# A change to a kernel

A Trainium2 kernel in raw Bass. Each change is traced through the code before it is run; then its result is given, and at the end why.

## The inputs

From the reference program:

~~~python
kernel_name = 'mk_gnn_preln_d4_gnn_r8_d9ea29'
~~~

The reference program's inputs, by name, type and shape:

~~~text
x: float32 [12500, 64]
src: int32 [200000]
dst: int32 [200000]
edge_attr_8: float32 [200000, 8]
L0_gnn_pp_W1: float32 [64, 64]
L0_gnn_pp_b1: float32 [64]
L0_gnn_pp_W2: float32 [64, 64]
L0_gnn_pp_b2: float32 [64]
L0_gnn_pi_W1: float32 [128, 64]
L0_gnn_pi_b1: float32 [64]
L0_gnn_pi_W2: float32 [64, 64]
L0_gnn_pi_b2: float32 [64]
L0_gnn_pi_W3: float32 [64, 512]
L0_gnn_ii_W1: float32 [64, 64]
L0_gnn_ii_b1: float32 [64]
L0_gnn_ii_W2: float32 [64, 64]
L0_gnn_ii_b2: float32 [64]
L1_gnn_W1: float32 [64, 64]
L1_gnn_W2: float32 [64, 64]
L1_gnn_W3: float32 [64, 64]
L3_gnn_eps: float32 []
L3_gnn_W1: float32 [64, 64]
L3_gnn_b1: float32 [64]
L3_gnn_W2: float32 [64, 64]
L3_gnn_b2: float32 [64]
~~~

## The kernel

This version passes the check below. Parts that the changes do not touch are left out, as marked.

~~~python
import numpy as np
import concourse.bass as bass
from concourse import mybir
from contextlib import ExitStack
F32 = mybir.dt.float32
F16 = mybir.dt.float16
F8 = mybir.dt.float8e4
I32 = mybir.dt.int32
U8 = mybir.dt.uint8
ALU = mybir.AluOpType
ACT = mybir.ActivationFunctionType
AX = mybir.AxisListType
P = 128
D = 64
NB = 8
N_NODES = 12500
N_EDGES = 200000
# ... lines 18 to 21 left out
GT = TILES // GROUPS
GC = GT * P
BANKS = 4
BC = GC // BANKS
LO = 2048.0
UC = 64
# ... lines 28 to 33 left out
XT = 7
BD = 5
UB = -(-UC // BD)
BLOCKS = UNITS * UB
BQ = -(-BLOCKS // P)
FAR = 1 << 14
W = 64
ET = 8
HT = ET // 2
EG = ET * P
EH = EG // 2
STEPS = 98
EGROUPS = 2 * STEPS
ETILES = EGROUPS * ET
EP = ETILES * P
# ... lines 49 to 52 left out
ROWS = -(-N_EDGES // P) + 1
# ... lines 54 to 56 left out
    def __init__(self, eng, sem, start=0):
        self.eng, self.sem, self.start, self.n = eng, sem, start, 0
# ... lines 59 to 69 left out
    ch(nc.vector.tensor_reduce(out=s1, in_=x, op=ALU.add, axis=AX.X))
    ch(nc.vector.tensor_scalar(mean, s1, -1.0 / D, None, ALU.mult))
    ch(nc.vector.tensor_tensor(xc, x, mean.unsqueeze(2).to_broadcast(wide), ALU.add))
    ch(nc.vector.scalar_tensor_tensor(out=sq, in0=xc, scalar=1.0 / D, in1=xc, op0=ALU.mult, op1=ALU.mult))
# ... lines 74 to 78 left out
def split(nc, ch, v, table, tmp):
    ch(nc.vector.tensor_copy(table[:, :, 0:D], v))
    ch(nc.vector.tensor_tensor(tmp, v, table[:, :, 0:D], ALU.subtract))
    return nc.vector.tensor_scalar(table[:, :, D:2 * D], tmp, LO, None, ALU.mult)
def build(nc, w, out):
    x = w["x"]
    A = nc.dram_tensor("counts", (A_BYTES,), U8, kind="Internal").ap()
# ... lines 86 to 95 stand in the diff
        T = {}
        T["x"] = sb("x_sb", [P, TILES, D], F32)
        T["ident"] = sb("ident", [P, P], F32)
        T["M"] = sb("M_sb", [P, 4, D], F32)
        T["iib1"] = sb("iib1", [P, D], F32)
        T["eps"] = sb("eps", [P, 1], F32)
        T["deg"] = sb("deg", [P, TILES], F32)
        T["iota_w"] = sb("iota_w", [P, P], F32)
        T["group_base"] = sb("group_base", [P, GROUPS], F32)
        with ExitStack() as edge:
            esb = lambda n, s, d: edge.enter_context(nc.sbuf_tensor(n, s, d))
# ... lines 107 to 109 left out
            T["lane"] = esb("lane", [P, BQ * P + UB], F16)
            T["iota_n"] = esb("iota_n", [P, TILES * BD], F16)
# ... lines 112 to 127 stand in the diff
        sem = lambda n: c.enter_context(nc.semaphore(n))
        x_sb, ident = T["x"], T["ident"]
# ... lines 130 to 134 left out
        dT = sb("dT", [P, ETILES], I32)
# ... lines 136 to 141 left out
        iota_i = sb("iota_i", [P, P + 1 + BQ], I32)
        parity = sb("parity", [P, 1], I32)
        iota_c = sb("iota_c", [P, TILES * BD], I32)
        iota_p = sb("iota_p", [P, 1], F32)
# ... lines 146 to 150 left out
        near, far = sb("near", [P, BQ, P], F32), sb("far", [P, BQ, P], F32)
# ... lines 152 to 155 left out
        uv = sb("uv", [P, GT, 2, 2, 2, D], F16)
# ... lines 157 to 161 left out
        pib2 = sb("pib2", [D + 1, D], F32)
        Cab = sb("Cab", [D + 1, 2 * D], F32)
# ... lines 164 to 173 stand in the diff
        rows = pairs.rearrange("(r n) -> r n", n=2 * P)
        records = pairs.rearrange("(r n) -> r n", n=2)
        blk = c.enter_context(nc.Block())
        @blk.sync
        def _(sp):
            sp.dma_start(dT[:, :], w["dstT"]).then_inc(S["dT"], 16)
            sp.dma_start(targets, w["dst_seq"][EG:2 * EG + EP + EG].rearrange("(p h e) -> p h e", h=4, e=EH)).then_inc(S["targets"], 16)
            for r, t in ((w["src_row"], sA), (w["dst_row"], dA)):
# ... lines 182 to 187 stand in the diff
            sp.wait_ge(S["zrow"], 1)
            sp.dma_start(Ud[NP:NP + W, :], T["id_lo"][0:W, :].bitcast(F16).unsqueeze(1).to_broadcast([W, 2, P])).then_inc(S["st"], 16)
            sp.wait_ge(S["local"], 1)
            sp.dma_start(dst_local.rearrange("(p h e) -> p h e", h=4, e=EH), local).then_inc(S["kept"], 16)
            with sp.Fori(0, GROUPS) as g:
                sp.wait_ge(S["low"], 4 * g + 4)
# ... lines 194 to 199 stand in the diff
            sp.dma_start(irregular, fault_row[:, :]).then_inc(S["st"], 16)
            sp.wait_ge(S["st"], 16 * (2 * GROUPS + 2))
        @blk.gpsimd
        def _(pool):
# ... lines 204 to 209 stand in the diff
            pool.wait_ge(S["id0"], 1)
            pool.affine_select(out=ident[:, :], in_=ident[:, :], compare_op=ALU.not_equal, fill=1.0,
                               base=0, pattern=[[-1, P]], channel_multiplier=1).then_inc(S["ident"], 1)
# ... lines 213 to 219 left out
        def _(act):
            loads = [(ppW1[:, :], w["pp_W1"]), (ppW2[:, :], w["pp_W2"]), (piW2[:, :], w["pi_W2"]), (iiW1[:, :], w["ii_W1"]),
                     (piW1T[:, 0, 0:D], w["pi_W1T"][:, 0:D]), (piW1T[:, 1, 0:D], w["pi_W1T"][:, D:2 * D]), (piW1T[:, 1, D:D + 1], w["pi_b1"]),
                     (W3T[:, :, :], w["pi_W3T"]), (ppb1[:, :], w["pp_b1"]), (ppb2[:, :], w["pp_b2"]),
                     (pib2[D:D + 1, :], w["pi_b2"].rearrange("d a -> a d")), (T["iib1"][:, :], w["ii_b1"].to_broadcast([P, D]))]
# ... lines 225 to 230 stand in the diff
            cols = [512, 512, 512, GC - 3 * 512]
            act.wait_ge(S["eps"], 1)
            with act.Fori(0, GROUPS) as g:
                act.wait_ge(S["var"], g + 1)
                nc.scalar.activation(small[:, 2, :], small[:, 2, :], ACT.Sqrt, bias=T["eps"][:, :]).then_inc(S["root"], 1)
# ... lines 236 to 252 left out
            for i in range(2 * BQ // 4):
                act.wait_ge(S["turned"], i + 1)
                to = T["cell"] if i < BQ // 4 else T["lane"]
# ... lines 256 to 258 left out
        def _(dve):
# ... lines 260 to 270 left out
            nc.vector.memset(T["bias_ones"][:, :], 0.0)
            nc.vector.memset(T["plan"][:, ETILES:ETILES + ET], 0)
# ... lines 273 to 279 stand in the diff
            ch(nc.vector.tensor_scalar(parity[:, :], iota_i[:, P:P + 1], 1, None, ALU.bitwise_and))
# ... lines 281 to 292 stand in the diff
            dve.wait_ge(S["local"], 1)
            nc.vector.tensor_copy(base_row[:, :], dT[0:1, :]).then_inc(S["base"], 1)
            dve.wait_ge(S["basebc"], 1)
# ... lines 296 to 302 left out
            base = samples[:, :].rearrange("p (g t) -> p g t", t=HT)[:, :, 0]
# ... lines 304 to 316 left out
            for s in range(1, REACH + 1):
                ch(nc.vector.tensor_tensor(t1[:, 0:near_by], t2[:, 0:near_by], t2[:, s:s + near_by], ALU.bitwise_xor))
                ch(nc.vector.scalar_tensor_tensor(out=pairs_seen[:, 0:near_by], in0=t1[:, 0:near_by], scalar=0.0, in1=pairs_seen[:, 0:near_by], op0=ALU.is_equal, op1=ALU.add))
# ... lines 320 to 325 stand in the diff
            ch(nc.vector.tensor_tensor(near[:, :, :], ends[:, :, :, 1], start_of, ALU.is_lt))
            ch(nc.vector.tensor_reduce(out=found[:, :], in_=near[:, :, :], op=ALU.add, axis=AX.X))
            nc.vector.scalar_tensor_tensor(out=at[:, :], in0=row_of[:, :], scalar=float(P), in1=found[:, :], op0=ALU.mult, op1=ALU.add).then_inc(S["rec_at"], 1)
            dve.wait_ge(S["wtsdone"], 1)
            nc.vector.tensor_tensor(Cab[D:D + 1, D:2 * D], Cab[D:D + 1, D:2 * D], pib2[D:D + 1, :], ALU.add).then_inc(S["cab"], 1)
# ... lines 331 to 336 left out
            ch(nc.vector.tensor_copy(T["bias_rows"][0:1, 0, :], T["iib1"][0:1, :]))
            ch(nc.vector.tensor_tensor(T["iib1"][0:1, :], T["iib1"][0:1, :], T["bias_rows"][0:1, 0, :], ALU.subtract))
            ch(nc.vector.tensor_scalar(T["bias_rows"][32:33, 0, :], T["iib1"][0:1, :], LO, None, ALU.mult))
            for i in range(0, 33, 32):
                ch(nc.vector.tensor_copy(T["bias_rows"][i:i + 1, 1:ET, :], T["bias_rows"][i:i + 1, 0, :].unsqueeze(1).to_broadcast([1, ET - 1, D])))
# ... lines 342 to 348 left out
                    nc.vector.tensor_tensor(rest[:, ks, :, :], v, uv[:, ks, :, 0, 0, :], ALU.subtract).then_inc(S["tb_lo"], 1)
# ... lines 350 to 352 left out
                    nc.vector.tensor_scalar(uv[:, ks, 1, 1, :, :], rest[:, ks, 1, :].unsqueeze(2).to_broadcast(twice), LO, None, ALU.mult).then_inc(S["low"], 1)
# ... lines 354 to 378 left out
        def _(pe):
            mm = nc.tensor.matmul
# ... lines 381 to 398 left out
                pe.sem_inc(S["passed"], 1)
# ... lines 400 to 406 left out
                    pe.sem_inc(S["passed"], 1)
# ... lines 408 to 410 left out
                    pe.sem_inc(S["passed"], 1)
# ... lines 412 to 415 left out
                        pe.sem_inc(S["passed"], 1)
# ... lines 417 to 429 left out
                last.then_inc(S["turned"], 1)
            pe.wait_ge(S["faults"], 1)
# ... lines 432 to 445 stand in the diff
        from_node = two(sb, "from_node", [P, EG], F16)
        to_node = two(sb, "to_node", [P, ET, W], F32)
        gathered = two(sb, "gathered", [P, ET, 2, 2 * D], F16)
        msg = two(sb, "msg", [P, ET, D + 1], F32)
        lane_hot = two(sb, "lane_hot", [P, UB, P], F16)
# ... lines 451 to 462 stand in the diff
        target = sb("target", [P, ET], I32)
# ... lines 464 to 471 stand in the diff
            with eng.If(flag < 1):
                regular(eng)
# ... lines 474 to 482 stand in the diff
        taken_out = lambda g, i: 2 + UB * g + (i + 1)
        @blk.sync
        def _(sp):
# ... lines 486 to 492 stand in the diff
                        sp.dma_start(window[q][:, h, :], Ud.rearrange("n (s d) -> (n s) d", s=2)[bass.ds(bases[h] * 2, 2 * W), :]).then_inc(S[f"placed{q}"], 16)
                    load_basis(sp, g, basis[q], S[f"loaded{q}"])
# ... lines 495 to 497 left out
                    sp.sem_inc(S["passed"], 1)
# ... lines 499 to 506 left out
                    keep(t, 1)
                load(2 * STEPS + 1, STEPS, 1)
# ... lines 509 to 520 stand in the diff
                    sp.sem_inc(S["passed"], 1)
                    at = messages[bass.ds(g * EG, EG), :].rearrange("(t p) d -> p t d", p=P)
                    sp.dma_start(at, msg[0][:, :, :]).then_inc(V["stored"], 16)
                sp.wait_ge(V["stored"], 16 * EGROUPS)
# ... lines 525 to 528 left out
                        sp.sem_inc(S["passed"], 1)
# ... lines 530 to 534 left out
        def _(pool):
# ... lines 536 to 545 left out
            def general(pool):
                with pool.Fori(0, EGROUPS) as g:
                    pool.wait_ge(V["u"], 2 * g)
                    pool.sem_inc(S["passed"], 1)
# ... lines 550 to 552 left out
                    pool.sem_inc(S["passed"], 1)
                    for end, nodes in enumerate((Us, Ud)):
                        for i in range(ET):
                            pool.indirect_dma_start(gathered[end][:, i, :, :].rearrange("p s d -> p (s d)"), None, nodes, bass.IndirectOffsetOnAxis(ap=ends[:, end, i:i + 1], axis=0)).then_inc(V["rows"], 16)
                pool.wait_ge(V["rows"], 32 * ET * EGROUPS)
            choose(pool, regular, general)
# ... lines 559 to 565 stand in the diff
                        if i == 0:
                            act.wait_ge(S[f"kept{q}"], 16 * t)
                        n = min(BD, UC - BD * i)
                        act.wait_ge(S["counted"], multiplied(g, i))
# ... lines 570 to 587 stand in the diff
            def regular(dve):
# ... lines 589 to 598 stand in the diff
                    dve.wait_ge(S[f"u{q}"], 2 * t)
                    nc.vector.tensor_scalar(from_node[q][:, :], dst_all[q][:, :], T["row_node"][:, :], T["row_scale"][:, :], ALU.is_equal, ALU.mult).then_inc(S[f"from{q}"], 1)
                def place_to(t, q):
                    g = 2 * t + q
                    dve.wait_ge(S["summed"], g)
                    places = T["dloc"][:, bass.ds(g * ET, ET)].unsqueeze(2).to_broadcast([P, ET, W])
                    nc.vector.tensor_tensor(to_node[q][:, :, :], ps_iota[:, 0:W].unsqueeze(1).to_broadcast([P, ET, W]), places, ALU.is_equal).then_inc(S[f"to{q}"], 1)
                def place_lanes(t, q):
# ... lines 607 to 624 stand in the diff
                        dve.wait_ge(S["summed"], g + 1)
                        dve.wait_ge(S["added"], 2 * g + h)
                        there = aggT[:, bass.ds(bases[h], W)]
                        nc.vector.tensor_tensor(there, there, ps_w[0:D + 1, h, :], ALU.add).then_inc(S["added"], 1)
                place_from(0, 0)
# ... lines 630 to 660 stand in the diff
                with dve.Fori(0, GROUPS) as group:
                    with dve.Fori(0, EGROUPS) as g:
                        n = group * EGROUPS + g
                        dve.wait_ge(V["back"], 32 * n + 32)
# ... lines 665 to 670 left out
                            nc.vector.tensor_scalar(hot[i % 2], places[:, :], place[:, i:i + 1], None, ALU.is_equal).then_inc(V["hot"], 1)
                    for b in range(BANKS):
                        dve.wait_ge(V["used"], ET * EGROUPS * (group + 1))
                        nc.vector.tensor_copy(aggT[:, bass.ds(group * GC + b * BC, BC)], banks[b][0:D + 1, 0:BC]).then_inc(V["taken"], 1)
            choose(dve, regular, general)
        @blk.tensor
        def _(pe):
            mm = nc.tensor.matmul
            def regular(pe):
                pe.wait_ge(S["init"], 1)
                pe.sem_inc(S["m_done"], 4)
                pe.sem_inc(S["counted"], UB)
                def count(g, q, blocks):
                    for i in blocks:
                        if i == 0:
                            pe.wait_ge(S["lanes"], g + 1)
                        pe.wait_ge(S["cells"], written(g, i))
                        pe.wait_ge(S["emptied"], taken_out(g, i) - 2)
                        pe.sem_inc(S["passed"], 1)
                        mm(ps_c[(UB * q + i) % 2][:, 0:TILES * BD], lane_hot[q][:, i, :], cell_hot[i][:, :], start=True, stop=True).then_inc(S["counted"], 1)
                def sum_half(q, n, before, h):
# ... lines 692 to 695 left out
                        pe.sem_inc(S["passed"], 1)
                    for i in range(HT * h, HT * h + HT):
                        last = mm(ps_w[0:D + 1, h, :], msg[q][:, i, :], to_node[q][:, i, :], start=(i % HT == 0), stop=(i % HT == HT - 1))
                    if h:
                        last.then_inc(S["summed"], 1)
                def join(t, q, h):
# ... lines 702 to 739 stand in the diff
            def general(pe):
                pe.wait_ge(V["dve"], 1)
# ... lines 742 to 762 stand in the diff
                    pe.wait_ge(V["back"], 32 * n + 32)
                    for i in range(ET):
                        pe.wait_ge(V["hot"], ET * n + i + 1)
                        pe.sem_inc(S["passed"], 1)
# ... lines 767 to 776 left out
def after_edges(nc, T, x, w):
    with ExitStack() as c:
        sb = lambda n, s, d: c.enter_context(nc.sbuf_tensor(n, s, d))
        sem = lambda n: c.enter_context(nc.semaphore(n))
# ... lines 781 to 784 left out
        S = {n: sem("f_" + n) for n in "w0 w x0 x used read passed".split()}
# ... lines 786 to 822 left out
def dense(nc, T, A_units, w, out, G):
    with ExitStack() as c:
        sb = lambda n, s, d: c.enter_context(nc.sbuf_tensor(n, s, d))
        sem = lambda n: c.enter_context(nc.semaphore(n))
        x_sb, ident, deg = T["x"], T["ident"], T["deg"]
# ... lines 828 to 844 left out
        S = {n: sem("d_" + n) for n in "w w0 wready deg1 deg2 dve var root input a_free staged tp tp_out sums agg_out post read hidden hidden_out passed".split()}
        a_in = [sem(f"d_a_in{i}") for i in range(SLOTS)]
        ends = sb("ends_d", [P, 2, XT], I32)
        place = sb("place_d", [P, XT], F32)
        places = sb("places_d", [P, GC], F16)
        rows = sb("rows_d", [P, XT, D], F32)
        ring_bytes = ring[:, :, :, :, :].rearrange("p s u k c -> p (s u k c)")
        hot = [ring_bytes[:, 2 * GC * i:2 * GC * (i + 1)].bitcast(F16) for i in range(XT)]
        V = {n: sem("g_" + n) for n in "table ends rows known gathered placed hot used".split()}
# ... lines 854 to 885 left out
                            sp.sem_inc(S["passed"], 1)
# ... lines 887 to 891 left out
                    sp.sem_inc(S["passed"], 1)
# ... lines 893 to 904 left out
                    pool.sem_inc(S["passed"], 1)
# ... lines 906 to 913 left out
                pool.sem_inc(S["passed"], 1)
                pool.dma_reset()
                pool.sem_clear(V["rows"])
                pool.sem_clear(V["ends"])
# ... lines 918 to 926 left out
                    pool.sem_inc(S["passed"], 1)
        @blk.scalar
        def _(act):
# ... lines 930 to 932 left out
            def root(n):
# ... lines 934 to 962 left out
        def _(dve):
# ... lines 964 to 969 left out
            nc.vector.tensor_scalar(IHL[D:P, :], ident[D:P, D:P], 1.0 / LO, None, ALU.mult).then_inc(S["w0"], 1)
# ... lines 971 to 986 left out
                dve.sem_inc(S["passed"], 1)
                ch(centre_and_scale(nc, ch, x_sb[:, at, :], xc[:, :, :], sq[:, :, :], small, to, S["var"], S["root"], n))
            for k in range(GT):
                nc.vector.tensor_scalar(places[:, k * P:(k + 1) * P], T["iota_w"][:, :], float(k * P), None, ALU.add).then_inc(V["placed"], 1)
# ... lines 991 to 999 left out
                        nc.vector.tensor_scalar(hot[i], places[:, :], place[:, i:i + 1], None, ALU.is_equal).then_inc(V["hot"], 1)
# ... lines 1001 to 1006 left out
                        dve.sem_inc(S["passed"], 1)
# ... lines 1008 to 1019 left out
            for n, kind in enumerate(KINDS):
                to = table[(n + 1) % 2]
# ... lines 1022 to 1066 left out
        def _(pe):
            mm = nc.tensor.matmul
# ... lines 1069 to 1074 left out
                pe.sem_inc(S["passed"], 1)
# ... lines 1076 to 1085 left out
                    pe.sem_inc(S["passed"], 1)
# ... lines 1087 to 1098 left out
                pe.sem_inc(S["passed"], 1)
# ... lines 1100 to 1109 left out
                pe.sem_inc(S["passed"], 1)
# ... lines 1111 to 1120 left out
                    pe.sem_inc(S["passed"], 1)
# ... lines 1122 to 1164 left out
                    pe.sem_inc(S["passed"], 1)
# ... lines 1166 to 1168 left out
    after = (P - 1) * SPAN + KW - N_EDGES
# ... lines 1170 to 1172 left out
def edge_pairs(src, dst):
    pad = ROWS * P - N_EDGES
    pairs = np.stack([np.concatenate([src, np.zeros(pad, np.int32)]), np.concatenate([dst, np.full(pad, FAR, np.int32)])], axis=1)
    return np.ascontiguousarray(pairs.reshape(-1)).astype(np.int32)
def lay_out(x, src, dst, edge_attr_8, **w):
    flat = np.ascontiguousarray
    pad = EP - N_EDGES
    src_row, dst_row = padded_edges(src, dst)
    tiles = lambda a, v: flat(np.concatenate([a, np.full(pad, v, np.int32)]).reshape(ETILES, P).T)
    return {
# ... lines 1183 to 1189 stand in the diff
        "pi_b1": w["L0_gnn_pi_b1"].reshape(D, 1), "pi_W2": w["L0_gnn_pi_W2"], "pi_b2": w["L0_gnn_pi_b2"].reshape(D, 1),
        "pi_W3T": flat(w["L0_gnn_pi_W3"].reshape(D, D, NB).transpose(1, 2, 0)),
# ... lines 1192 to 1207 left out
~~~

## The check

Each version is built for the chip and then run in the instruction-level simulator with its race detector on. The run must end, and the outputs must be finite and agree with the reference within bounds. A version can fail by a data race, a semaphore race, a deadlock, NaN or inf, wrong values, a read of memory that it has not written, or a refusal by the build. The simulator fills memory that was never written with NaN and refuses most reads of bytes that still belong to an earlier tile.

## Change 1, to the kernel above

~~~diff
--- before.py
+++ after.py
@@ -86,10 +86,11 @@
     Us = nc.dram_tensor("u_source", (NP, 4 * D), F16, kind="Internal").ap()
     Ud = nc.dram_tensor("u_target", (NP + W, 4 * D), F16, kind="Internal").ap()
     dst_local = nc.dram_tensor("dst_local", (EP + 2 * EG,), F16, kind="Internal").ap()
+    basis16 = nc.dram_tensor("basis_halves", (2 * NB, EP + 2 * EG), F16, kind="Internal").ap()
     messages = nc.dram_tensor("messages", (EP, D + 1), F32, kind="Internal").ap()
     rows16 = nc.dram_tensor("feature_rows", (NP, D), F32, kind="Internal").ap()
     irregular = nc.dram_tensor("irregular", (1, 1), I32, kind="Internal").ap()
-    G = {"messages": messages, "rows": rows16, "irregular": irregular, "src": w["srcT"], "dst": w["dstT"], "dst_local": dst_local}
+    G = {"messages": messages, "rows": rows16, "irregular": irregular, "src": w["srcT"], "dst": w["dstT"], "dst_local": dst_local, "basis16": basis16}
     A_units = A.rearrange("(u p k c) -> u p k c", u=UNITS, p=P, k=TILES)
     with ExitStack() as ctx:
         sb = lambda n, s, d: ctx.enter_context(nc.sbuf_tensor(n, s, d))
@@ -112,16 +113,17 @@
             T["id_hi"] = esb("id_hi", [P, P], F16)
             T["id_lo"] = esb("id_lo", [P, P], F16)
             T["bases"] = esb("bases", [1, 2 * EGROUPS + 6], I32)
+            T["pick"] = esb("pick", [2 * NB, 4, P], F16)
             T["row_node"] = esb("row_node", [P, 1], F32)
             T["row_scale"] = esb("row_scale", [P, 1], F32)
             T["bias_rows"] = esb("bias_rows", [33, ET, D], F16)
             T["bias_ones"] = esb("bias_ones", [33, P], F16)
-            prepare(nc, T, x, w, Us, Ud, dst_local, irregular)
+            prepare(nc, T, x, w, Us, Ud, dst_local, basis16, irregular)
             T["aggT"] = esb("aggT", [D + 1, NP + W], F32)
             edges(nc, T, A_units, Us, Ud, w, G)
             after_edges(nc, T, x, w)
         dense(nc, T, A_units, w, out, G)
-def prepare(nc, T, x, w, Us, Ud, dst_local, irregular):
+def prepare(nc, T, x, w, Us, Ud, dst_local, basis16, irregular):
     with ExitStack() as c:
         sb = lambda n, s, d: c.enter_context(nc.sbuf_tensor(n, s, d))
         ps = lambda n, s: c.enter_context(nc.psum_tensor(n, s, F32))
@@ -164,10 +166,19 @@
         DP = (EP + 2 * EG) // (4 * EH)
         targets = rec[0:DP, :, :].rearrange("p q n -> p (q n)")[:, 0:4 * EH].rearrange("p (h e) -> p h e", h=4)
         local = far[0:DP, :, :].rearrange("p q n -> p (q n)")[:, 0:2 * EH].bitcast(F16).rearrange("p (h e) -> p h e", h=4)
+        BP = 8
+        BW = NB * (EP + 2 * EG) // P // BP
+        early = uv[:, :, :, :, :, :].rearrange("p k s h t d -> p (k s h t d)").bitcast(F32)
+        bas = [early[:, i * BW:(i + 1) * BW] for i in range(2)]
+        bas16 = [sb("bas16", [P, 2, BW], F16)[:, :, :], near[:, :, :].rearrange("p q e -> p (q e)").bitcast(F16)[:, 0:2 * BW].rearrange("p (h n) -> p h n", h=2)]
+        pick_i = sb("pick_i", [2 * NB, 4, 2, D], I32)
+        pick_b, pick_s = sb("pick_b", [2 * NB, 1], F32), sb("pick_s", [2 * NB, 1], F32)
+        basis_rows = w["basisT"].rearrange("b (s n) -> (b s) n", s=P // NB)
+        half_rows = basis16.rearrange("(h b) (s n) -> h (b s) n", h=2, s=P // NB)
         psA = ps("psA", [P, 4, 512])
         psB = ps("psB", [P, 4, 512])
         S = {n: sem("p_" + n) for n in (
-            "x keys srcT dT targets local kept zrow w w0 iotas id0 ident dve wts wtsdone cab base basebc h_ready tp tp_ev z1 z1_ev z2 z2_ev tb tb_ev tb_lo low st xinit var root eps "
+            "x keys srcT dT bas0 bas1 bas_hi bas_rest bas_lo bas_out0 bas_out1 targets local kept zrow w w0 iotas id0 ident dve wts wtsdone cab base basebc h_ready tp tp_ev z1 z1_ev z2 z2_ev tb tb_ev tb_lo low st xinit var root eps "
             "chunk_at chunk rec_at rec cell lane turned turned_ev faults faultsum fault_out passed".split())}
         n_weights = 12
         pairs = w["pairs"]
@@ -182,6 +193,16 @@
                 lap = bass.AP(tensor=r.tensor, offset=r.offset, ap=[[SPAN, P], [1, KW]])
                 sp.dma_start(t[:, :], lap).then_inc(S["keys"], 16)
             sp.dma_start(x_sb[:, 0:TILES - 1, :], x[0:(TILES - 1) * P, :].rearrange("(k p) d -> p k d", p=P)).then_inc(S["x"], 16)
+            def basis_in(i):
+                sp.dma_start(bas[i % 2], basis_rows[:, i * BW:(i + 1) * BW]).then_inc(S[f"bas{i % 2}"], 16)
+            for i in range(2):
+                basis_in(i)
+            for i in range(BP):
+                sp.wait_ge(S["bas_lo"], i + 1)
+                for h in range(2):
+                    sp.dma_start(half_rows[h, :, i * BW:(i + 1) * BW], bas16[i % 2][:, h, :]).then_inc(S[f"bas_out{i % 2}"], 16)
+                if i + 2 < BP:
+                    basis_in(i + 2)
             sp.wait_ge(S["xinit"], 1)
             sp.dma_start(x_sb[0:TAIL, TILES - 1, :], x[(TILES - 1) * P:N_NODES, :]).then_inc(S["x"], 16)
             sp.dma_start(T["plan"][:, 0:ETILES], w["srcT"]).then_inc(S["srcT"], 16)
@@ -194,6 +215,8 @@
                 sp.dma_start(Us.rearrange("(k p) d -> p k d", p=P)[:, bass.ds(g * GT, GT), :], uv[:, :, 0, :, :, :].rearrange("p k s h d -> p k (s h d)")).then_inc(S["st"], 16)
                 sp.dma_start(Ud[0:NP, :].rearrange("(k p) d -> p k d", p=P)[:, bass.ds(g * GT, GT), :], uv[:, :, 1, :, :, :].rearrange("p k s h d -> p k (s h d)")).then_inc(S["st"], 16)
             sp.wait_ge(S["kept"], 16)
+            for i in range(2):
+                sp.wait_ge(S[f"bas_out{i}"], 16 * BP)
             sp.wait_ge(S["st"], 16 * (2 * GROUPS + 1))
             sp.wait_ge(S["srcT"], 16)
             sp.wait_ge(S["fault_out"], 1)
@@ -204,6 +227,7 @@
             nc.gpsimd.iota(iota_i[:, 0:P], pattern=[[1, P]], base=0, channel_multiplier=0).then_inc(S["iotas"], 1)
             nc.gpsimd.iota(iota_i[:, P:P + 1], pattern=[[0, 1]], base=0, channel_multiplier=1).then_inc(S["iotas"], 1)
             nc.gpsimd.iota(iota_i[:, P + 1:P + 1 + BQ], pattern=[[P, BQ]], base=0, channel_multiplier=1).then_inc(S["iotas"], 1)
+            nc.gpsimd.iota(pick_i[:, :, :, :], pattern=[[2, 4], [1, 2], [0, D]], base=0, channel_multiplier=0).then_inc(S["iotas"], 1)
             nc.gpsimd.iota(iota_c[:, :], pattern=[[1, TILES * BD]], base=0, channel_multiplier=0).then_inc(S["iotas"], 1)
             nc.gpsimd.memset(x_sb[:, TILES - 1, :], 0.0).then_inc(S["xinit"], 1)
             nc.gpsimd.memset(ident[:, :], 0.0).then_inc(S["id0"], 1)
@@ -225,6 +249,13 @@
             assert len(loads) == n_weights
             for t, a in loads:
                 act.dma_start(t, a).then_inc(S["w"], 16)
+            for i in range(BP):
+                act.wait_ge(S[f"bas{i % 2}"], 16 * (i // 2 + 1))
+                if i >= 2:
+                    act.wait_ge(S[f"bas_out{i % 2}"], 32 * (i // 2))
+                nc.scalar.copy(bas16[i % 2][:, 0, :], bas[i % 2]).then_inc(S["bas_hi"], 1)
+                act.wait_ge(S["bas_rest"], i + 1)
+                nc.scalar.activation(bas16[i % 2][:, 1, :], bas[i % 2], ACT.Copy, scale=LO).then_inc(S["bas_lo"], 1)
             act.wait_ge(S["wts"], 1)
             nc.scalar.copy(Cab[:, :], psA[0:D + 1, 0, 0:2 * D])
             nc.scalar.copy(T["M"][:, :, :], psA[:, 2, 0:4 * D].rearrange("p (c m) -> p c m", c=4)).then_inc(S["wtsdone"], 1)
@@ -273,7 +304,7 @@
             nc.vector.memset(T["lane"][:, BQ * P:BQ * P + UB], -1.0)
             nc.vector.memset(T["cell"][:, BQ * P:BQ * P + UB], -1.0)
             nc.vector.memset(faults[:, 6:7], 1.0)
-            dve.wait_ge(S["iotas"], 4)
+            dve.wait_ge(S["iotas"], 5)
             nc.vector.tensor_copy(T["iota_w"][:, :], iota_i[:, 0:P])
             nc.vector.tensor_copy(T["iota_n"][:, :], iota_c[:, :])
             nc.vector.tensor_copy(iota_p[:, :], iota_i[:, P:P + 1])
@@ -281,12 +312,20 @@
             ch(nc.vector.tensor_scalar(T["row_scale"][:, :], parity[:, :], 1.0 / LO - 1.0, 1.0, ALU.mult, ALU.add))
             ch(nc.vector.tensor_scalar(parity[:, :], iota_i[:, P:P + 1], 1, None, ALU.logical_shift_right))
             ch(nc.vector.tensor_copy(T["row_node"][:, :], parity[:, :]))
+            ch(nc.vector.tensor_scalar(parity[0:2 * NB, :], iota_i[0:2 * NB, P:P + 1], NB - 1, None, ALU.bitwise_and))
+            ch(nc.vector.tensor_copy(pick_b[:, :], parity[0:2 * NB, :]))
+            ch(nc.vector.tensor_scalar(pick_s[:, :], iota_p[0:2 * NB, :], NB - 0.5, 1.0 / LO - 1.0, ALU.is_gt, ALU.mult))
+            ch(nc.vector.tensor_scalar(pick_s[:, :], pick_s[:, :], 1.0, None, ALU.add))
+            nc.vector.tensor_scalar(T["pick"][:, :, :].rearrange("r k p -> r (k p)"), pick_i[:, :, :, :].rearrange("r k h d -> r (k h d)"), pick_b[:, :], pick_s[:, :], ALU.is_equal, ALU.mult)
             nc.vector.memset(T["bias_ones"][0:1, :], 1.0)
             nc.vector.memset(T["bias_ones"][32:33, :], 1.0 / LO)
             ch(nc.vector.tensor_copy(block_f[:, :], iota_i[:, P + 1:P + 1 + BQ]))
             ch(nc.vector.tensor_scalar(unit_i[:, :], block_f[:, :], 5042.0, None, ALU.mult))
             ch(nc.vector.tensor_scalar(unit_i[:, :], unit_i[:, :], 16, None, ALU.logical_shift_right))
             ch(nc.vector.scalar_tensor_tensor(out=first[:, :], in0=block_f[:, :], scalar=float(BD), in1=unit_i[:, :], op0=ALU.mult, op1=ALU.subtract))
+            for i in range(BP):
+                dve.wait_ge(S["bas_hi"], i + 1)
+                nc.vector.tensor_tensor(bas[i % 2], bas[i % 2], bas16[i % 2][:, 0, :], ALU.subtract).then_inc(S["bas_rest"], 1)
             dve.wait_ge(S["targets"], 16)
             nc.vector.tensor_tensor(local, targets, targets[:, :, 0].unsqueeze(2).to_broadcast([DP, 4, EH]), ALU.subtract).then_inc(S["local"], 1)
             dve.wait_ge(S["dT"], 16)
@@ -320,6 +359,7 @@
             ch(nc.vector.tensor_reduce(out=faults[:, 2:3], in_=pairs_seen[:, 0:near_by], op=ALU.add, axis=AX.X))
             ch(nc.vector.tensor_scalar(faults[:, 2:3], faults[:, 2:3], 8.5, None, ALU.is_gt))
             dve.wait_ge(S["chunk"], 16 * BQ)
+            dve.wait_ge(S["bas_out1"], 16 * BP)
             lines = [P, BQ, P]
             ends = rec[:, :, :].rearrange("p q (e h) -> p q e h", h=2)
             start_of = first[:, :].unsqueeze(2).to_broadcast(lines)
@@ -432,14 +472,15 @@
             pe.wait_ge(S["turned_ev"], 2 * BQ // 4)
             mm(psB[0:1, 3, 0:1], faults[:, 5:6], faults[:, 6:7], start=True, stop=True).then_inc(S["faultsum"], 1)
 def edges(nc, T, A_units, Us, Ud, w, G):
-    dst_seq, basisT = w["dst_seq"], w["basisT"]
+    dst_seq, basis16 = w["dst_seq"], G["basis16"]
     with ExitStack() as c:
         sb = lambda n, s, d: c.enter_context(nc.sbuf_tensor(n, s, d))
         ps = lambda n, s: c.enter_context(nc.psum_tensor(n, s, F32))
         sem = lambda n: c.enter_context(nc.semaphore(n))
         two = lambda f, n, *a: [f(f"{n}{q}", *a) for q in range(2)]
         spare = T["x"][:, :, :].rearrange("p k d -> p (k d)")
-        basis = [sb("basis", [P, 4, EG], F32), spare[:, 0:4 * EG].rearrange("p (b e) -> p b e", b=4)]
+        basis = two(sb, "basis", [2 * NB, EG], F16)
+        u = [sb(f"u{i}", [P, 512], F32) for i in range(4)]
         z = [sb(f"z{i}", [P, 4, 512], F32) for i in range(3)] + [spare[:, 4 * EG:4 * EG + 2048].rearrange("p (b e) -> p b e", b=4)]
         dst_all = two(sb, "dst_all", [P, EG], F16)
         window = two(sb, "window", [P, 2, 2 * D], F16)
@@ -451,12 +492,14 @@
         cell_hot = [sb(f"cell_hot{i}", [P, TILES * BD], F16) for i in range(UB)]
         unit = two(sb, "unit", [P, TILES, UC], F8)
         ps_u = two(ps, "ps_u", [P, 512])
-        ps_m = two(ps, "ps_m", [P, ET, D])
-        ps_w = ps("ps_w", [P, 2, W])
-        ps_iota = ps("ps_iota", [P, P])
+        ps_b = two(ps, "ps_b", [P, 512])
+        ps_m = ps("ps_m", [P, ET, D])
+        ps_wi = ps("ps_wi", [P, 512])
+        ps_w = ps_wi[:, 0:2 * W].rearrange("p (h n) -> p h n", h=2)
+        ps_iota = ps_wi[:, 2 * W:2 * W + P]
         ps_c = two(ps, "ps_c", [P, 512])
         aggT = T["aggT"]
-        S = {n: sem("e_" + n) for n in ("init iota from0 from1 to0 to1 loaded0 loaded1 placed0 placed1 rows0 rows1 u0 u1 z_done m_done tanh0 tanh1 summed added "
+        S = {n: sem("e_" + n) for n in ("init iota from0 from1 to0 to1 loaded0 loaded1 placed0 placed1 rows0 rows1 u0 u1 u_out z_done m_done copied tanh0 tanh1 summed added "
                                         "lanes cells counted emptied kept0 kept1 passed").split()}
         messages = G["messages"]
         ends = sb("ends", [P, 2, ET], I32)
@@ -464,8 +507,8 @@
         place = sb("place", [P, ET], F32)
         places = spare[:, 0:GC]
         hot = [t[:, :, :].rearrange("p b e -> p (b e)")[:, 0:GC] for t in z[0:2]]
-        banks = [t[:, :] for t in ps_u] + [t[:, :, :].rearrange("p t d -> p (t d)") for t in ps_m]
-        V = {n: sem("v_" + n) for n in "dve basis ends rows u z m tanh stored back placed hot used taken".split()}
+        banks = [t[:, :] for t in (*ps_u, *ps_b)]
+        V = {n: sem("v_" + n) for n in "dve basis ends rows u u_out copied z m tanh stored back placed hot used taken".split()}
         blk = c.enter_context(nc.Block())
         def choose(eng, regular, general):
             flag = eng.value_load(G["irregular"], min_val=0, max_val=1)
@@ -474,9 +517,7 @@
             with eng.Else():
                 general(eng)
         def load_basis(eng, g, to, signal):
-            for h in range(2):
-                rows = basisT[bass.ds(2 * g + h, 1), :].to_broadcast([D, 4 * EG])
-                eng.dma_start(to[h * D:(h + 1) * D, :, :].rearrange("p b e -> p (b e)"), rows).then_inc(signal, 16)
+            eng.dma_start(to[:, :], basis16[:, bass.ds(g * EG, EG)]).then_inc(signal, 16)
         base_of = lambda eng, g, h: eng.value_load(T["bases"][0:1, bass.ds(2 * g + 2 + h, 1)], min_val=0, max_val=N_NODES)
         written = lambda g, i: UB * g + (i + 1)
         multiplied = lambda g, i: UB + UB * g + (i + 1)
@@ -486,7 +527,7 @@
             def regular(sp):
                 def load(g, t, q):
                     bases = [base_of(sp, g, h) for h in range(2)]
-                    sp.wait_ge(S["z_done"], 4 * t + 2 * q)
+                    sp.wait_ge(S["z_done"], 16 * t + 8 * q + 8)
                     sp.sem_inc(S["passed"], 1)
                     sp.dma_start(dst_all[q][:, :], G["dst_local"][bass.ds(g * EG, EG)].unsqueeze(0).to_broadcast([P, EG])).then_inc(S[f"placed{q}"], 16)
                     for h in range(2):
@@ -509,12 +550,12 @@
                 for q in range(2):
                     keep(STEPS - 1, q)
                 for q in range(2):
-                    sp.wait_ge(S[f"loaded{q}"], 32 * (STEPS + 1))
+                    sp.wait_ge(S[f"loaded{q}"], 16 * (STEPS + 1))
                     sp.wait_ge(S[f"placed{q}"], 48 * (STEPS + 1))
                     sp.wait_ge(S[f"kept{q}"], 16 * STEPS)
             def general(sp):
                 with sp.Fori(0, EGROUPS) as g:
-                    sp.wait_ge(V["z"], 2 * g)
+                    sp.wait_ge(V["z"], 8 * g)
                     sp.sem_inc(S["passed"], 1)
                     load_basis(sp, g, basis[0], V["basis"])
                     sp.wait_ge(V["tanh"], g + 1)
@@ -559,7 +600,13 @@
         @blk.scalar
         def _(act):
             def regular(act):
+                act.wait_ge(S["init"], 1)
                 act.sem_inc(S["emptied"], 2)
+                act.sem_inc(S["u_out"], 2)
+                def take_u(t, q, h):
+                    act.wait_ge(S[f"u{q}"], 2 * t + h + 1)
+                    act.wait_ge(S["z_done"], 16 * t + 8 * q + 4 * h + 4)
+                    nc.scalar.copy(u[2 * q + h][:, :], ps_u[h][:, :]).then_inc(S["u_out"], 1)
                 def empty(t, q, blocks):
                     g = 2 * t + q
                     for i in blocks:
@@ -570,18 +617,28 @@
                         act.sem_inc(S["passed"], 1)
                         got = ps_c[(UB * q + i) % 2][:, 0:TILES * BD].rearrange("p (k j) -> p k j", j=BD)
                         nc.scalar.copy(unit[q][:, :, BD * i:BD * i + n], got[:, :, 0:n], saturate=False).then_inc(S["emptied"], 1)
+                for h in range(2):
+                    take_u(0, 0, h)
                 with act.Fori(0, STEPS) as t:
                     for q in range(2):
-                        empty(t, q, range(0, UB - 1))
+                        following = (t, 1) if q == 0 else (t + 1, 0)
+                        for h in range(2):
+                            take_u(*following, h)
+                            empty(t, q, [h])
+                        empty(t, q, range(2, UB - 1))
                         act.wait_ge(S["m_done"], 4 + 4 * t + 2 * q + 2)
-                        nc.scalar.activation(msg[q][:, :, 0:D], ps_m[q][:, :, :], ACT.Tanh).then_inc(S[f"tanh{q}"], 1)
+                        nc.scalar.activation(msg[q][:, :, 0:D], ps_m[:, :, :], ACT.Tanh).then_inc(S[f"tanh{q}"], 1)
                         empty(t, q, [UB - 1])
             def general(act):
                 with act.Fori(0, EGROUPS) as g:
+                    for h in range(2):
+                        act.wait_ge(V["u"], 2 * g + h + 1)
+                        act.wait_ge(V["z"], 8 * g)
+                        nc.scalar.copy(u[h][:, :], ps_u[h][:, :]).then_inc(V["u_out"], 1)
                     act.wait_ge(V["m"], 2 * g + 2)
                     act.wait_ge(V["stored"], 16 * g)
                     act.sem_inc(S["passed"], 1)
-                    nc.scalar.activation(msg[0][:, :, 0:D], ps_m[0][:, :, :], ACT.Tanh).then_inc(V["tanh"], 1)
+                    nc.scalar.activation(msg[0][:, :, 0:D], ps_m[:, :, :], ACT.Tanh).then_inc(V["tanh"], 1)
             choose(act, regular, general)
         @blk.vector
         def _(dve):
@@ -589,10 +646,10 @@
                 nc.vector.memset(aggT[:, :], 0.0)
                 for q in range(2):
                     nc.vector.memset(msg[q][:, :, :], 1.0)
-                nc.vector.tensor_copy(ps_iota[:, :], T["iota_w"][:, :]).then_inc(S["iota"], 1)
+                nc.vector.tensor_copy(ps_iota, T["iota_w"][:, :]).then_inc(S["iota"], 1)
                 nc.vector.memset(to_node[1][:, :, :], 0.0)
                 dve.sem_inc(S["init"], 1)
-                dve.sem_inc(S["z_done"], 2)
+                dve.sem_inc(S["z_done"], 16)
                 dve.wait_ge(S["iota"], 1)
                 def place_from(t, q):
                     dve.wait_ge(S[f"placed{q}"], 48 * t + 48)
@@ -607,18 +664,19 @@
                     g = 2 * t + q
                     dve.wait_ge(S["counted"], UB * g)
                     lanes = T["lane"][:, bass.ds(g * UB, UB)].unsqueeze(2).to_broadcast([P, UB, P])
-                    nc.vector.tensor_tensor(lane_hot[q][:, :, :], ps_iota[:, :].unsqueeze(1).to_broadcast([P, UB, P]), lanes, ALU.is_equal).then_inc(S["lanes"], 1)
+                    nc.vector.tensor_tensor(lane_hot[q][:, :, :], ps_iota.unsqueeze(1).to_broadcast([P, UB, P]), lanes, ALU.is_equal).then_inc(S["lanes"], 1)
                 def place_cells(t, q, blocks):
                     g = 2 * t + q
                     for i in blocks:
                         dve.wait_ge(S["counted"], multiplied(g - 1, i))
                         nc.vector.tensor_scalar(cell_hot[i][:, :], T["iota_n"][:, :], T["cell"][:, bass.ds(g * UB + i, 1)], None, ALU.is_equal).then_inc(S["cells"], 1)
-                def multiply(t, q, h):
-                    n = 4 * t + 2 * q + h
-                    dve.wait_ge(S[f"loaded{q}"], 32 * t + 32)
-                    dve.wait_ge(S[f"u{q}"], 2 * t + h + 1)
-                    dve.wait_ge(S["m_done"], n + 1)
-                    nc.vector.tensor_tensor(z[2 * q + h][:, :, :], ps_u[h][:, :].unsqueeze(1).to_broadcast([P, 4, 512]), basis[q][:, :, 512 * h:512 * h + 512], ALU.mult).then_inc(S["z_done"], 1)
+                def multiply(t, q, n):
+                    g, h, k = 2 * t + q, n // 4, n % 4
+                    if k == 0:
+                        dve.wait_ge(S["u_out"], 2 * g + h + 3)
+                        dve.wait_ge(S["m_done"], 2 * g + h + 1)
+                    dve.wait_ge(S["copied"], 8 * g + n + 1)
+                    nc.vector.tensor_tensor(z[2 * q + h][:, k, :], ps_b[n % 2][:, :], u[2 * q + h][:, :], ALU.mult).then_inc(S["z_done"], 1)
                 def add(g):
                     bases = [base_of(dve, g - 1, h) for h in range(2)]
                     for h in range(2):
@@ -630,31 +688,43 @@
                 place_from(0, 1)
                 place_lanes(0, 0)
                 place_cells(0, 0, range(UB))
-                for h in range(2):
-                    multiply(0, 0, h)
+                for n in range(8):
+                    multiply(0, 0, n)
                 with dve.Fori(0, STEPS) as t:
                     for q in range(2):
                         g = 2 * t + q
                         following = (t, 1) if q == 0 else (t + 1, 0)
                         place_to(t, q)
+                        multiply(*following, 0)
                         place_from(t + 1, q)
-                        multiply(*following, 0)
-                        place_cells(*following, range(0, 2))
                         multiply(*following, 1)
+                        place_cells(*following, [0, 1])
+                        multiply(*following, 2)
+                        place_cells(*following, [2])
+                        multiply(*following, 3)
                         place_lanes(*following)
+                        multiply(*following, 4)
+                        place_cells(*following, [3])
+                        multiply(*following, 5)
+                        place_cells(*following, [4])
+                        multiply(*following, 6)
+                        place_cells(*following, [5])
+                        multiply(*following, 7)
                         add(g)
-                        place_cells(*following, range(2, UB))
+                        place_cells(*following, range(6, UB))
                 add(EGROUPS)
             def general(dve):
                 ch = Chain(dve, V["dve"])
                 nc.vector.memset(aggT[:, :], 0.0)
                 ch(nc.vector.memset(msg[0][:, :, :], 1.0))
                 with dve.Fori(0, EGROUPS) as g:
-                    for h in range(2):
-                        dve.wait_ge(V["basis"], 32 * g + 32)
-                        dve.wait_ge(V["u"], 2 * g + h + 1)
-                        dve.wait_ge(V["m"], 2 * g)
-                        nc.vector.tensor_tensor(z[h][:, :, :], ps_u[h][:, :].unsqueeze(1).to_broadcast([P, 4, 512]), basis[0][:, :, 512 * h:512 * h + 512], ALU.mult).then_inc(V["z"], 1)
+                    for n in range(8):
+                        h, k = n // 4, n % 4
+                        if k == 0:
+                            dve.wait_ge(V["u_out"], 2 * g + h + 1)
+                            dve.wait_ge(V["m"], 2 * g)
+                        dve.wait_ge(V["copied"], 8 * g + n + 1)
+                        nc.vector.tensor_tensor(z[h][:, k, :], ps_b[n % 2][:, :], u[h][:, :], ALU.mult).then_inc(V["z"], 1)
                 for k in range(GT):
                     last = nc.vector.tensor_scalar(places[:, k * P:(k + 1) * P], T["iota_w"][:, :], float(k * P), None, ALU.add)
                 ch(last)
@@ -702,38 +772,50 @@
                     if h == 0:
                         pe.wait_ge(S[f"from{q}"], t + 1)
                         pe.wait_ge(S[f"rows{q}"], 16 * ET * (t + 1))
-                    pe.wait_ge(S["z_done"], 4 * t + 2 * q + h + 1)
+                    pe.wait_ge(S["u_out"], 4 * t + 2 * q + h + 1)
                     pe.sem_inc(S["passed"], 1)
                     mm(ps_u[h][:, :], window[q][:, h, :], from_node[q][:, 512 * h:512 * h + 512], start=True, stop=False)
                     for i in range(HT):
                         mm(ps_u[h][:, i * P:(i + 1) * P], gathered[q][:, HT * h + i, 0, :], T["id_hi"][:, :], start=False, stop=False)
                         last = mm(ps_u[h][:, i * P:(i + 1) * P], gathered[q][:, HT * h + i, 1, :], T["id_lo"][:, :], start=False, stop=(i == HT - 1))
                     last.then_inc(S[f"u{q}"], 1)
+                def copy_basis(t, q, n):
+                    if n == 0:
+                        pe.wait_ge(S[f"loaded{q}"], 16 * t + 16)
+                    pe.wait_ge(S["z_done"], 8 * (2 * t + q) + n + 15)
+                    pe.sem_inc(S["passed"], 1)
+                    mm(ps_b[n % 2][:, :], T["pick"][:, n % 4, :], basis[q][:, 512 * (n // 4):512 * (n // 4) + 512], start=True, stop=True).then_inc(S["copied"], 1)
                 for h in range(2):
                     join(0, 0, h)
+                for n in range(8):
+                    copy_basis(0, 0, n)
                 with pe.Fori(0, STEPS) as t:
                     for q in range(2):
                         g = 2 * t + q
                         following = (t, 1) if q == 0 else (t + 1, 0)
-                        join(*following, 0)
-                        count(g, q, [0])
-                        join(*following, 1)
-                        count(g, q, [1])
+                        for h in range(2):
+                            join(*following, h)
+                            copy_basis(*following, h)
+                            count(g, q, [h])
                         for h in range(2):
                             sum_half(1 - q, t + q, g, h)
+                            copy_basis(*following, 2 + h)
                             count(g, q, [2 + h])
-                        pe.wait_ge(S[f"tanh{q}"], t)
+                        pe.wait_ge(S[f"tanh{1 - q}"], t + q)
                         pe.sem_inc(S["passed"], 1)
-                        mm(ps_m[q][:, :, :].rearrange("p t d -> p (t d)"), T["bias_ones"][:, :], T["bias_rows"][:, :, :].rearrange("p t d -> p (t d)"), start=True, stop=False)
-                        for h in range(2):
-                            pe.wait_ge(S["z_done"], 4 * t + 2 * q + h + 3)
-                            pe.sem_inc(S["passed"], 1)
-                            for i in range(HT):
-                                for k in range(4):
-                                    last = mm(ps_m[q][:, HT * h + i, :], z[2 * q + h][:, k, i * P:(i + 1) * P], T["M"][:, k, :], start=False, stop=(h == 1 and i == HT - 1 and k == 3))
-                                if i == HT - 1:
-                                    last.then_inc(S["m_done"], 1)
-                                count(g, q, [4 + HT * h + i])
+                        mm(ps_m[:, :, :].rearrange("p t d -> p (t d)"), T["bias_ones"][:, :], T["bias_rows"][:, :, :].rearrange("p t d -> p (t d)"), start=True, stop=False)
+                        for i in range(ET):
+                            h = i // HT
+                            if i % HT == 0:
+                                pe.wait_ge(S["z_done"], 16 * t + 8 * q + 4 * h + 20)
+                                pe.sem_inc(S["passed"], 1)
+                            for k in range(4):
+                                last = mm(ps_m[:, i, :], z[2 * q + h][:, k, i % HT * P:(i % HT + 1) * P], T["M"][:, k, :], start=False, stop=(i == ET - 1 and k == 3))
+                            if i % HT == HT - 1:
+                                last.then_inc(S["m_done"], 1)
+                            count(g, q, [4 + i])
+                            if i < 4:
+                                copy_basis(*following, 4 + i)
                         count(g, q, [UB - 1])
                 for h in range(2):
                     sum_half(1, STEPS, EGROUPS, h)
@@ -742,21 +824,27 @@
                 with pe.Fori(0, EGROUPS) as g:
                     pe.wait_ge(V["rows"], 32 * ET * (g + 1))
                     for h in range(2):
-                        pe.wait_ge(V["z"], 2 * g)
+                        pe.wait_ge(V["z"], 8 * g)
                         pe.sem_inc(S["passed"], 1)
                         for i in range(4):
                             for n in range(4):
                                 last = mm(ps_u[h][:, i * P:(i + 1) * P], gathered[n // 2][:, 4 * h + i, n % 2, :], T["id_lo" if n % 2 else "id_hi"][:, :], start=(n == 0), stop=(n == 3))
                         last.then_inc(V["u"], 1)
+                    pe.wait_ge(V["basis"], 16 * g + 16)
+                    for n in range(8):
+                        if n >= 2:
+                            pe.wait_ge(V["z"], 8 * g + n - 1)
+                        pe.sem_inc(S["passed"], 1)
+                        mm(ps_b[n % 2][:, :], T["pick"][:, n % 4, :], basis[0][:, 512 * (n // 4):512 * (n // 4) + 512], start=True, stop=True).then_inc(V["copied"], 1)
                     pe.wait_ge(V["tanh"], g)
                     pe.sem_inc(S["passed"], 1)
-                    mm(ps_m[0][:, :, :].rearrange("p t d -> p (t d)"), T["bias_ones"][:, :], T["bias_rows"][:, :, :].rearrange("p t d -> p (t d)"), start=True, stop=False)
+                    mm(ps_m[:, :, :].rearrange("p t d -> p (t d)"), T["bias_ones"][:, :], T["bias_rows"][:, :, :].rearrange("p t d -> p (t d)"), start=True, stop=False)
                     for h in range(2):
-                        pe.wait_ge(V["z"], 2 * g + h + 1)
+                        pe.wait_ge(V["z"], 8 * g + 4 * h + 4)
                         pe.sem_inc(S["passed"], 1)
                         for i in range(4):
                             for k in range(4):
-                                last = mm(ps_m[0][:, 4 * h + i, :], z[h][:, k, i * P:(i + 1) * P], T["M"][:, k, :], start=False, stop=(h == 1 and i == HT - 1 and k == 3))
+                                last = mm(ps_m[:, HT * h + i, :], z[h][:, k, i * P:(i + 1) * P], T["M"][:, k, :], start=False, stop=(h == 1 and i == HT - 1 and k == 3))
                         last.then_inc(V["m"], 1)
                 pe.wait_ge(V["tanh"], EGROUPS)
                 def add_up(n, first=False, final=False):
@@ -1183,7 +1271,7 @@
         "x": x, "src_row": src_row, "dst_row": dst_row, "pairs": edge_pairs(src, dst),
         "srcT": tiles(src, 0), "dstT": tiles(dst, N_NODES),
         "dst_seq": np.concatenate([np.zeros(EG, np.int32), dst, np.full(pad + 2 * EG, N_NODES, np.int32)]),
-        "basisT": flat(np.concatenate([edge_attr_8, np.zeros((pad + 2 * EG, NB), np.float32)]).reshape(EGROUPS + 2, EG, 4, 2).transpose(0, 3, 2, 1)).reshape(2 * EGROUPS + 4, 4 * EG),
+        "basisT": flat(np.concatenate([edge_attr_8, np.zeros((pad + 2 * EG, NB), np.float32)]).T),
         "pp_W1": w["L0_gnn_pp_W1"], "pp_b1": w["L0_gnn_pp_b1"].reshape(D, 1),
         "pp_W2": w["L0_gnn_pp_W2"], "pp_b2": w["L0_gnn_pp_b2"].reshape(D, 1),
         "pi_W1T": flat(w["L0_gnn_pi_W1"].reshape(2, D, D).transpose(2, 0, 1)).reshape(D, 2 * D),
~~~

### Trace

1. Hunks in order.
- DRAM `basis16` [16, EP+2·EG] F16; SBUF `T["pick"]`; `prepare` takes `basis16`.
- `bas` aliases `uv`, `bas16[1]` aliases `near`; `pick_i`, `pick_b`, `pick_s`; seven `bas*` semaphores.
- SP: basis load and store loop, final waits on `bas_out`.
- Pool: a fifth iota. ACT: high and low halves. DVE: `iotas` 5, `pick`, remainder, wait on `bas_out1`.
- `edges`: `basis` as two F16 tiles, `u[0..3]`; PSUM `ps_b`×2, one `ps_m`, `ps_wi` holding `ps_w` and `ps_iota`; semaphores `u_out`, `copied`.
- One DMA in `load_basis`; SP waits recounted.
- ACT `take_u`; DVE `multiply` in 8 parts, `z_done` preset 16; PE `copy_basis`, `tanh{1-q}` wait; the general path likewise.
- `basisT` becomes [8, EP+2·EG].

2. Shapes. EP = 196·8·128 = 200704, EP+2·EG = 202752. BW = 8·202752/128/8 = 1584; a row of `basis_rows` holds 12672 = 8·1584. `bas` needs 12672 B of `uv`, which holds GT·1024 B. TILES is left out; 12500 nodes give 98 tiles, and the fourth entry of `cols`, GC−1536 in (0, 512], with GT dividing 98 gives GT = 14, 14336 B: it fits. `bas16[1]` needs 6336 B of `near` (BQ·512 B), so BQ ≥ 13. UB = 13; one unit per edge group gives 196·13 = 2548 blocks, BQ = 20; UNITS itself is left out. PSUM in `edges`: 2+2+1+1+2 = 8 banks, full but legal. `edges` drops a 16 KiB tile and adds 12 KiB; the `prepare` total cannot be formed.

3. Prepare ring. Trip i: ACT waits `bas{i%2}` ≥ 16(i//2+1), copies, DVE waits `bas_hi` ≥ i+1 and subtracts, ACT waits `bas_rest` ≥ i+1 and scales, SP waits `bas_lo` ≥ i+1, stores two halves and loads i+2 into `bas[i%2]`. Both readers of that buffer are finished by `bas_lo`. Trip 2 rewrites `bas16[0]` after `bas_out0` ≥ 32, trip 7 after `bas_out1` ≥ 96. Can later DMAs fill these counts? Trip i's stores need `bas_lo` ≥ i+1, which follows the wait, so no. Totals: 4 trips·32 = 128 = `16 * BP`.

4. Cycles in `prepare`. ACT's loop needs only SP's loads and DVE's subtracts; SP reaches the loop with no wait before it. DVE's lines 260 to 270, ahead of its loop, are left out.

5. Aliases. `near` is written at `is_lt` after `dve.wait_ge(S["bas_out1"], 16 * BP)`, which covers the last store from `bas16[1]`. The writers of `uv` are left out; the printed DVE one follows `wtsdone`, which ACT raises after its last read of `bas`.

6. `iotas`. One waiter printed, at 5, met only by all five increments.

7. Values. `pick_i[r,k,h,d]` = 2k+h; `pick_b` = r&7; `pick_s` = 1 for r<8, 1/LO above. So `pick[:,k,:]` gives partition 64h+d the value hi+lo/2048 of basis 2k+h, the layout the old reshape (EG,4,2) produced. Rows `h*8+b` of `basis16` match. `parity` is rewritten after a chained copy; `iota_p` is written unchained but chained DVE instructions follow before its read. Both pointer scalars are F32. The `pick` matmul has K = 16, N = 512, F16 operands, one bank. The final `pick` write has no increment, but its reader is in the next block.

8. `z_done` counting. Multiply (g,n) completes at 16+8g+n+1. `copy_basis` waits 8g+n+15, which is multiply (g,n−2), the last reader of `ps_b[n%2]`: (0,0) waits 15, preset; (0,2) waits 17; (1,0) waits 23 = (0,6). The message matmul for half h waits 8g+4h+20 = (g,4h+3). `take_u` waits 8g+4h+4 = (g−2,4h+3), the last reader of `u[2q+h]`. SP's load waits 8g+8 = (g−2,7), which follows `copied` for the last read of `basis[q]`, and `u_out`, hence the joins that read `window[q]`. For g = 0 the value 8 is met by the single preset of 16; waits 4 and 8 of `take_u` likewise have one increment that meets them.

9. `u_out`. `take_u`(g,h) completes at 2g+h+3, the multiply's wait. `join` waits 2g+h+1 = `take_u`(g−1,h), the only reader of `ps_u[h]`. `m_done` ≥ 2g+h+1 is half (g−2,h−... ) counted: half (g,h) ends at 2g+h+5, so this is (g−2,h), the reader of `z[2q+h]`.

10. Single `ps_m`. Group g's bias matmul waits `tanh{1-q}` ≥ t+q: q=1, `tanh0` ≥ t+1; q=0, `tanh1` ≥ t. Both are group g−1's tanh. Tanh waits `m_done` ≥ 2g+6, the last write.

11. Cycle test, trip g, f = g+1. PE: join(f,0), copy 0, count 0, join(f,1), copy 1, count 1. ACT: take_u(f,0), empty 0, take_u(f,1), empty 1. Each ACT wait is met by an earlier PE item. DVE `place_to` waits `summed` ≥ g, raised in PE trip g−1. `place_cells(f,[i])` waits count(g,i): cells 0,1 precede multiply 2, and PE's count 1 precedes copy 2; copy 4 needs multiply 2, behind only counts 0,1; copy 7 needs multiply 5, behind cell 3. `place_lanes(f)` waits `counted` ≥ 13g+13, count(g−1,12). The last trip uses loads up to group 197, issued at the end of SP. No printed cycle.

12. `ps_wi`. `ps_w` is columns 0 to 127, `ps_iota` columns 128 to 255, of one 2 KiB bank. Before the change they were two PSUM tensors. PE writes `mm(ps_w[0:D + 1, h, :], ...)`, partitions 0 to 64, three quadrants; DVE reads `ps_iota` on all 128 partitions in `place_to` and `place_lanes`. The Trainium skill, "PSUM — Partial Sum Buffer", states that two engines on one bank and quadrant collide even at disjoint columns, and must be kept apart by semaphore.

13. Is `place_to(g)` ordered against `sum_half` in PE trip g? `place_to` precedes multiply(f,0). PE's `sum_half` h=0 follows copies 0,1, which wait only on multiplies (g,6),(g,7); copy 2, which waits multiply(f,0), comes after it. `sum_half` sums group g−1 from `to_node[1-q]`, so it needs `to{1-q}`, not this `place_to`; `added` for group g−2 also precedes `place_to(g)` on DVE, as do the cells for counts 0,1. Its waits (692 to 695) are left out, but they date from separate banks. Nothing printed orders the pair; at g = 0 `place_to(0,0)` and `sum_half(1,0,0,0)` meet, PE waiting only on `z_done` ≥ 24. `place_lanes(f)` is later: it follows multiply 3, copy 3 follows `sum_half` h=1, so that read is ordered; the next `sum_half` needs the later `add`.

14. `start=True` on `ps_w` clears bits, not data, so `ps_iota` keeps its values; h=0 and h=1 groups run one after the other.

15. General path. `ps_u[h]` rewrite waits `V["z"]` ≥ 8g, after `u_out`; copy n waits 8g+n−1 = multiply n−2; copies 0,1 follow the 8g wait. `banks` reuse follows `tanh`.

16. Weighing. Counts, values and aliases close. The fault on the printed lines is step 13: a DVE read and PE writes in bank `ps_wi` with no wait, on every group. It should be met first, as a bank conflict, unless left-out waits cover it or `prepare` lacks space. A data race is forecast.

Verdict before the run: it fails with a data race (chance of passing: 36 in 100).

### Result

The version failed with a data race.

~~~text
PsumBankConflict: PSUM bank conflict (core 0): PE WRITE(ps_wi) and the earlier DVE READ(ps_wi) both use PSUM bank 5, partitions 0-31, and nothing orders them: the earlier instruction is DVE instruction #277 and engine PE is only synchronized with DVE instructions through #276.
Prior Instruction I-6765 : DVE TensorTensor out=[dt.float32@to_node0_set:[[512, 128], [1, 512]]] in=[dt.float32@ps_wi_set+128:[[512, 128], [0, 8], [1, 64]], dt.float32@dloc_set:R[DVE_tmp_6770][[1568, 128], [1, 8], [0, 64]]] op=AluOpType.is_equal  update:S[e_to0]++1
Current Instruction I-7609 :  PE Matmult out=[dt.float32@ps_wi_set:[[512, 65], [1, 64]]] in=[dt.float32@to_node1_set:[[512, 128], [1, 64]], dt.float32@msg1_set:[[520, 128], [1, 65]]] start_tensor_calc=True stop_tensor_calc=False tile_size=(128, 128) tile_position=(0, 0) 
~~~

## Trying a fix

Step 13: DVE #277 is `place_to(0, 0)`, writing `to_node0` and raising `e_to0`; the matmul on `to_node1` and `msg1` is `sum_half(1, 0, 0, 0)`, with PE synchronized only through #276. The repair must make PE wait for trip g's `place_to` before either half.

~~~diff
--- before.py
+++ after.py
@@ -798,4 +798,5 @@
                             copy_basis(*following, h)
                             count(g, q, [h])
+                        pe.wait_ge(S[f"to{q}"], t + 1)
                         for h in range(2):
                             sum_half(1 - q, t + q, g, h)
~~~

`to{q}` reaches t+1 when `place_to(t, q)` completes, and DVE order puts the previous `place_lanes` before it. That `place_to` needs only `summed` ≥ g, and the DVE work before it needs only PE trip g-1, so no cycle appears. The later `place_lanes` follows copy 3, hence both halves; the final sums follow multiply 5. The main risk is a second fault hidden in the unprinted gather or summing waits. Chance of passing: 84 in 100.

The patched version passed the check.

The run confirms that one wait closes the conflict and that no hidden fault shows in the simulator; the patched version was not run on a chip. It cures the fault and keeps the shared bank, giving up the overlap of `place_to` with `sum_half`. "must make PE wait" is too strong: `place_to` could read `T["iota_w"]`. "needs only PE trip g-1" is false: `place_from` waits on SP's `placed{q}`, and `multiply` on ACT's `u_out`.

## Why change 1 failed

The deciding rule is in the Trainium skill, "PSUM — Partial Sum Buffer": two engines on one bank and quadrant collide even at disjoint columns. Before the change, `ps_w` and `ps_iota` were separate tensors; that they lay in separate banks is inferred from the passing check.

A chip would be harmed when the two overlap: that page gives `PSUM_COLLISION`, status 1004, and mostly wrong data for the reader, here the one-hot `to_node` (not run).

The trace in hindsight. The forecast was right, by the real cause. Steps 12 and 13 decided it. One word in step 13 is false: "waiting only on `z_done` ≥ 24". PE also waits there on `from1`, `rows1`, `u_out`, `loaded1`, `lanes`, `cells` and `emptied`; 24 is the newest printed DVE wait. The same "only" is false of "copies 0,1", since copy 0 also waits on `loaded`. Step 11's "Each ACT wait is met by an earlier PE item" is false too: `take_u` also waits on `z_done`, which DVE raises, and `empty` waits on `kept{q}`. Step 4 omits that ACT's loop also waits on SP's stores (`bas_out`). None of these changed the verdict.

Step 13 rested on the left-out waits of `sum_half`; the message shows they do not cover this read. Its claim about "the later `add`" remains unseen, but nothing turns on it: before the next `sum_half`, PE's printed copy 1 waits on multiply (f,7), which follows `place_lanes(f)` on DVE. "On every group" was shown for no group beyond the reported pair. Steps 2, 4 and 5 rested on left-out constants and writers; the patched version passed the whole check, which settles those for the simulator. No second fault was named, and none showed.

To carry over. When a change merges two PSUM tensors into one bank to free space, list every engine access to either part and find a semaphore for each cross-engine pair on a shared quadrant. Disjoint columns do not separate them, and the older waits were written for separate banks.
